# A change to a kernel

A Trainium2 kernel in Tile. Each change is traced through the code before it is run; then its result is given, and at the end why.

## The inputs

From the reference program:

~~~python
kernel_name = 'mk_conv_seq_d4_conv_nhwc64_59bde8'
~~~

The reference program's inputs, by name, type and shape:

~~~text
x: float32 [4, 64, 64, 64]
L0_conv_Wq: float32 [64, 64]
L0_conv_bq: float32 [64]
L0_conv_Wk: float32 [64, 64]
L0_conv_bk: float32 [64]
L0_conv_Wv: float32 [64, 64]
L0_conv_bv: float32 [64]
L0_conv_gamma: float32 [1]
L1_conv_w_theta: float32 [64, 8]
L1_conv_w_phi: float32 [64, 8]
L1_conv_w_g: float32 [64, 32]
L1_conv_w_o: float32 [32, 64]
L1_conv_b_o: float32 [64]
L1_conv_u_theta: float32 [8]
L1_conv_u_phi: float32 [8]
L1_conv_u_g: float32 [32]
L1_conv_u_o: float32 [64]
L1_conv_sigma: float32 []
L2_conv_gn_w: float32 [64]
L2_conv_gn_b: float32 [64]
L2_conv_Wq: float32 [64, 64]
L2_conv_bq: float32 [64]
L2_conv_Wk: float32 [64, 64]
L2_conv_bk: float32 [64]
L2_conv_Wv: float32 [64, 64]
L2_conv_bv: float32 [64]
L2_conv_Wp: float32 [64, 64]
L2_conv_bp: float32 [64]
L3_conv_gamma: float32 [64]
L3_conv_beta: float32 [64]
L3_conv_wq: float32 [64, 64]
L3_conv_bq: float32 [64]
L3_conv_wk: float32 [64, 64]
L3_conv_bk: float32 [64]
L3_conv_wv: float32 [64, 64]
L3_conv_bv: float32 [64]
L3_conv_wp: float32 [64, 64]
L3_conv_bp: float32 [64]
~~~

## The kernel

This version passes the check below. Parts that the changes do not touch are left out, as marked.

~~~python
from contextlib import ExitStack
import concourse.bass as bass
import concourse.tile as tile
from concourse import mybir
from concourse.bass import ds
from concourse.masks import make_identity
FP = mybir.dt.float32
I32 = mybir.dt.int32
AF = mybir.ActivationFunctionType
ALU = mybir.AluOpType
AX = mybir.AxisListType
PSUM = bass.MemoryType.PSUM
SUM_MIN, SUM_MAX = 1e-25, 1e30
def general_path(tc: tile.TileContext, a: dict, out: bass.AP):
    ctx = ExitStack()
    with ctx:
        nc = tc.nc
        x = a["x"]
        B, H, W, C = x.shape
        N = H * W
        P = 128
        NB = N // P
        CH = 1024
        NCH = N // CH
        const = ctx.enter_context(tc.tile_pool(name="const", bufs=1))
        small = ctx.enter_context(tc.tile_pool(name="small", bufs=4))
        xin_p = ctx.enter_context(tc.tile_pool(name="xin", bufs=2))
        xa_p = ctx.enter_context(tc.tile_pool(name="xa", bufs=2))
        qk_p = ctx.enter_context(tc.tile_pool(name="qk", bufs=1))
        v_p = ctx.enter_context(tc.tile_pool(name="v", bufs=2))
        p_p = ctx.enter_context(tc.tile_pool(name="p", bufs=9))
        pt_p = ctx.enter_context(tc.tile_pool(name="pt", bufs=3))
        o_p = ctx.enter_context(tc.tile_pool(name="o", bufs=2))
        ps_s = ctx.enter_context(tc.tile_pool(name="ps_s", bufs=2, space=PSUM))
        ps_t = ctx.enter_context(tc.tile_pool(name="ps_t", bufs=2, space=PSUM))
        ps_o = ctx.enter_context(tc.tile_pool(name="ps_o", bufs=2, space=PSUM))
        def s_tile():
            return ps_s.tile([P, CH], FP, tag="s", name="s")
        def t_tile():
            return ps_t.tile([P, 512], FP, tag="t", name="t")
        def o_tile():
            return ps_o.tile([P, 512], FP, tag="o", name="o")
        def load_x(b):
            t = xin_p.tile([P, NB, C], FP, tag="xin", name="xin")
            half = NB // 2
            src = x[b].rearrange("h w c -> (h w) c").rearrange("(t p) c -> p t c", p=P)
            nc.sync.dma_start(t[:, :half, :], src[:, :half, :])
            nc.sync.dma_start(t[:, half:, :], src[:, half:, :])
            return t
        xin = load_x(0)
        def ctile(shape, name):
            return const.tile(shape, FP, tag=name, name=name)
        def column(dst, src):
            nc.scalar.dma_start(dst, src.rearrange("(c o) -> c o", o=1))
        def rows(dst, src):
            nc.scalar.dma_start(dst, src.partition_broadcast(dst.shape[0]))
# ... lines 57 to 70 left out
        def twice(name, src):
            t = ctile([C, 2, C], name)
            for i in range(2):
                nc.scalar.dma_start(t[:, i, :], src)
            return t.rearrange("p i f -> p (i f)")
        def column_twice(name, src):
            t = ctile([P, 1], name)
            for i in range(2):
                column(t[i * C : (i + 1) * C, :], src)
            return t
# ... lines 81 to 132 left out
            def col(name):
                return ctile([r, 1], f"{name}_{n}")
            def inverse_norm(dst, squares):
                nc.scalar.activation(dst, squares, AF.Sqrt)
                nc.vector.tensor_scalar(dst, dst, 1e-12, None, ALU.add)
                nc.vector.reciprocal(dst, dst)
# ... lines 139 to 171 left out
        def scores(dst, q, blk, k, c, kk, step):
            for i in range(2):
                r = slice(i * step, i * step + kk)
                nc.tensor.matmul(
                    dst[:, ds(i * 512, 512)],
                    q[r, ds(blk * P, P)],
                    k[r, ds(c * CH + i * 512, 512)],
                    start=True, stop=True,
                )
        def project(dst, w, rhs, m, evacuate):
            for c in range(NCH):
                s = s_tile()
                for i in range(2):
                    nc.tensor.matmul(
                        s[:m, ds(i * 512, 512)], w, rhs[:, ds(c * CH + i * 512, 512)],
                        start=True, stop=True,
                    )
                evacuate(c, dst, s)
        def biased(bias):
            def evacuate(c, dst, s):
                if c % 2 == 0:
                    nc.vector.tensor_scalar(dst[:, ds(c * CH, CH)], s, bias, None, ALU.add)
                else:
                    nc.scalar.activation(dst[:, ds(c * CH, CH)], s, AF.Identity, bias=bias)
            return evacuate
        def values(v, w, bias, rhs):
            for g in range(NB // 8):
                t = t_tile().rearrange("p (i f) -> p i f", f=C)
                for i in range(8):
                    nc.tensor.matmul(t[:, i, :], rhs[:, ds((g * 8 + i) * P, P)], w, start=True, stop=True)
                nc.vector.tensor_tensor(
                    v[:, g * 8 : g * 8 + 8, 0:C], t, bias.unsqueeze(1).to_broadcast([P, 8, C]), ALU.add
                )
        def attention(q, k, v, kk, step, nch, d, group, finish):
# ... lines 206 to 209 left out
            def stage_s(u):
                blk, c = divmod(u, nch)
                if c == 0:
                    nms[blk] = small.tile([P, nch], FP, tag=f"nm{nch}", name="nm")
                s = s_tile()
                scores(s, q, blk, k, c, kk, step)
                return s
            def stage_exp(u, s):
                blk, c = divmod(u, nch)
                nm = nms[blk]
                nc.vector.tensor_reduce(nm[:, c : c + 1], s, AX.X, ALU.max, negate=True)
                p = p_p.tile([P, CH], FP, tag="p", name="p")
                nc.scalar.activation(p, s, AF.Exp, bias=nm[:, c : c + 1])
                return p
            def stage_t(u, p):
                pt = pt_p.tile([P, 8, P], FP, tag="pt", name="pt")
                for h in range(2):
                    t = t_tile().rearrange("p (i f) -> p i f", f=P)
                    for i in range(4):
                        nc.tensor.transpose(t[:, i, :], p[:, ds((4 * h + i) * P, P)], ident)
                    if h == 0:
                        nc.vector.tensor_copy(pt[:, 0:4, :], t)
                    else:
                        nc.scalar.copy(pt[:, 4:8, :], t)
                return pt
# ... lines 235 to 248 left out
            def combine(blk, o):
# ... lines 250 to 252 left out
                if i == 0:
                    on[g] = o_p.tile([P, group, d], FP, tag=f"on{d}", name="on")
                if nch == 1:
                    total = o[:, 0, :]
                else:
                    least = small.tile([P, 1], FP, tag="least", name="least")
                    nc.vector.tensor_reduce(least, nm, AX.X, ALU.min)
                    wgt = small.tile([P, nch], FP, tag="wgt", name="wgt")
                    nc.scalar.activation(wgt, nm, AF.Exp, bias=least, scale=-1.0)
                    ow = small.tile([P, nch, d], FP, tag="ow", name="ow")
# ... lines 263 to 265 left out
                    total = small.tile([P, d], FP, tag="total", name="total")
                    nc.vector.tensor_reduce(total, ow.rearrange("p c f -> p f c"), AX.X, ALU.add)
                rz = small.tile([P, 1], FP, tag="rz", name="rz")
# ... lines 269 to 282 left out
        def transposed(o, d, name):
            t = t_tile()
            for i in range(4):
                nc.tensor.transpose(t[:d, ds(i * P, P)], o[:, i, :], ident)
            oT = o_p.tile([d, 512], FP, tag=name, name=name)
            nc.scalar.copy(oT, t[:d, :])
            return oT
        def big(name):
            return qk_p.tile([P, N], FP, tag=name, name=name)
        def xa(name):
            return xa_p.tile([C, N], FP, tag="xa", name=name)
        def layer0(xin):
# ... lines 295 to 303 left out
            v = v_p.tile([P, NB, C + 1], FP, tag="v", name="v0")
            values(v, wv0, bv0, xT)
            acc = [o_tile(), o_tile(), t_tile(), t_tile()]
            LAG = 6
            ps, vs, nms, zs = {}, {}, {}, {}
            for u in range(NB * NCH + LAG):
                if u < NB * NCH:
                    i, c = divmod(u, NCH)
                    if c == 0:
                        nms[i] = small.tile([P, NCH], FP, tag="nm0", name="nm0")
                        zs[i] = small.tile([P, NCH], FP, tag="z0", name="z0")
# ... lines 315 to 318 left out
                    p = ps[u] = p_p.tile([P, CH], FP, tag="p", name="p")
                    nc.scalar.activation(p, s, AF.Exp, bias=nm[:, c : c + 1], accum_out=z[:, c : c + 1])
                    if c == NCH - 1:
                        least = small.tile([P, 1], FP, tag="least", name="least")
                        nc.vector.tensor_reduce(least, nm, AX.X, ALU.min)
                        wgt = small.tile([P, NCH], FP, tag="wgt", name="wgt")
                        nc.scalar.activation(wgt, nm, AF.Exp, bias=least, scale=-1.0)
                        nc.vector.tensor_tensor(z, z, wgt, ALU.mult)
                        rz = small.tile([P, 1], FP, tag="rz", name="rz")
# ... lines 328 to 330 left out
                        vs[i] = o_p.tile([P, NCH, C], FP, tag="vs", name="vs")
# ... lines 332 to 354 left out
        def layer1(x1):
            q, k = big("q"), big("k")
            def plain(c, dst, s):
                (nc.vector.tensor_copy if c % 2 else nc.scalar.copy)(dst[:64, ds(c * CH, CH)], s[:64, :])
            def pooled(c, dst, s):
                nc.vector.tensor_reduce(
                    dst[:96, ds(c * (CH // 4), CH // 4)].rearrange("p (a b) -> p a b", b=W // 2),
                    s[:96, :].rearrange("p (a i b j) -> p a b i j", i=2, b=W // 2, j=2),
                    AX.XY, ALU.max,
                )
            project(q, wth1, x1, 64, plain)
            project(k, wpg1, x1, 96, pooled)
            M = N // 4
            g = v_p.tile([P, M // P, D2 + 1], FP, tag="g", name="g1")
            nc.gpsimd.memset(g[:, :, D2 : D2 + 1], 1.0)
            t = t_tile().rearrange("p (i f) -> p i f", f=D2)
            for i in range(M // P):
                nc.tensor.transpose(t[:, i, :], k[64:96, ds(i * P, P)], ident[64:96, 64:96])
            nc.vector.tensor_copy(g[:, :, 0:D2], t[:, 0 : M // P, :])
            x2 = xa("x2")
            def finish(i, o):
                oT = transposed(o, D2 + 1, "oT1")
                cols = ds(i * 512, 512)
                t = t_tile()
                nc.tensor.matmul(t[:C, :], wo1, oT, start=True, stop=True)
                nc.vector.scalar_tensor_tensor(
                    x2[:, cols], t[:C, :], sigma1, x1[:, cols], ALU.mult, ALU.add
                )
            attention(q, k, g, D8, 32, 1, D2 + 1, 4, finish)
            return x2
        def inverse_deviation(dst, var, eps):
            nc.vector.tensor_scalar(dst, var, eps, None, ALU.add)
            nc.scalar.activation(dst, dst, AF.Sqrt)
            nc.vector.reciprocal(dst, dst)
        def layer2(x2):
            G = C // 2
            xc, sq = big("q"), big("k")
            grouped = lambda ap: ap.rearrange("p (g r) -> p g r", g=G)
            stat = small.tile([C, G], FP, tag="stat2", name="stat2")
            mean = small.tile([C, G], FP, tag="mean2", name="mean2")
# ... lines 395 to 403 left out
            stat = small.tile([C, G], FP, tag="stat2", name="stat2")
# ... lines 405 to 407 left out
            rstd = small.tile([C, G], FP, tag="rstd2", name="rstd2")
            inverse_deviation(rstd, t[:C, :G], 1e-5)
            fac = small.tile([C, C], FP, tag="fac2", name="fac2")
# ... lines 411 to 422 left out
            v = v_p.tile([P, NB, H + 1], FP, tag="v", name="v2")
# ... lines 424 to 437 left out
            xe = xn.rearrange("p (t r) c -> p r t c", r=2)
            for g in range(NB // 8):
                t = t_tile()
                for r in range(2):
# ... lines 442 to 449 left out
            x2v, x3v = view(x2), view(x3)
            def finish(g, o):
                for r in range(2):
                    t = t_tile()
                    rr = slice(r * C, (r + 1) * C)
                    nc.tensor.matmul(t[:C, :], wp2[rr, :], o[rr, :, 0:H], start=True, stop=True)
                    nc.vector.scalar_tensor_tensor(
                        x3v[:, r, 8 * g : 8 * g + 8, :], t[:C, :].rearrange("p (t c) -> p t c", c=H), bp2,
                        x2v[:, r, 8 * g : 8 * g + 8, :], ALU.add, ALU.add,
                    )
            attention(q, k, v, H, H, NCH, H + 1, 8, finish)
            return x3
        def layer3(x3, dst):
            h, sq = xa("h3"), big("k")
            stat = small.tile([C, 1], FP, tag="stat3", name="stat3")
# ... lines 465 to 467 left out
            mean = small.tile([C, 1], FP, tag="mean3", name="mean3")
            nc.vector.tensor_copy(mean, t[:C, 0:1])
            nc.vector.tensor_scalar(h, x3, mean, None, ALU.subtract)
            stat = small.tile([C, 1], FP, tag="stat3", name="stat3")
# ... lines 472 to 474 left out
            fac = small.tile([C, 1], FP, tag="fac3", name="fac3")
# ... lines 476 to 481 left out
            v = v_p.tile([P, NB, C + 1], FP, tag="v", name="v3")
            nc.gpsimd.memset(v[:, :, C : C + 1], 1.0)
            values(v, wv3, bv3, h)
            def finish(g, o):
                oT = transposed(o, C + 1, "oT3")
                t = t_tile().rearrange("p (i f) -> p i f", f=C)
                for i in range(4):
                    nc.tensor.matmul(t[:, i, :], oT[:, ds(i * P, P)], wp3, start=True, stop=False)
                    nc.tensor.matmul(
                        t[:, i, :], h[:, ds((g * 4 + i) * P, P)], ident[:C, :C], start=False, stop=True
                    )
                y = o_p.tile([P, 4, C], FP, tag="y", name="y")
                nc.vector.tensor_copy(y, t[:, 0:4, :])
                nc.sync.dma_start(dst[:, g * 4 : g * 4 + 4, :], y)
            attention(q, k, v, C, C, NCH, C + 1, 4, finish)
        nc.vector.tensor_scalar(wq3, wq3, 0.125, None, ALU.mult)
        nc.vector.tensor_scalar(bq3, bq3, 0.125, None, ALU.mult)
# ... lines 499 to 504 left out
def fast_path(tc: tile.TileContext, a: dict, out: bass.AP, bad, read_flag):
    nc = tc.nc
    x = a["x"]
    B, H, W, C = x.shape
    N = H * W
    P = 128
    W2 = W // 2
    S = N // 2
    NC = S // 512
    NB = N // P
    D8, D2 = C // 8, C // 2
    MID, ALONE, LATE, END = range(4)
    ctx = ExitStack()
    ctx.enter_context(tc.manual_schedule())
    pool = lambda name, bufs, **kw: ctx.enter_context(tc.tile_pool(name=name, bufs=bufs, **kw))
    const, small = pool("const", 1), pool("small", 2)
    x_p, p_p, z_p, o_p = pool("x", 13), pool("p", 14), pool("z", 2), pool("o", 2)
    ps_s, ps_a = pool("ps_s", 2, space=PSUM), pool("ps_a", 4, space=PSUM)
    s_tile = lambda: ps_s.tile([P, 1024], FP, tag="s", name="s")
    acc_tile = lambda: ps_a.tile([P, 512], FP, tag="a", name="acc")
    x_tile = lambda name: x_p.tile([P, S], FP, tag="x", name=name)
    p_tile = lambda: p_p.tile([P, 1024], FP, tag="p", name="p")
    o_tile = lambda name: o_p.tile([P, 512], FP, tag=name, name=name)
    half = lambda i: slice(i * C, (i + 1) * C)
    quarter = lambda q: slice(q * 32, q * 32 + 32)
    chunk = lambda c: ds(c * 512, 512)
    wide = lambda j: ds(j * 1024, 1024)
    every = slice(0, P)
    def tokens(ap):
        return ap.rearrange("(k r) (i w) c -> r w k i c", r=4, i=2)
    def load_x(st, parts=((slice(None), lambda r, i: nc.sync.dma_start),)):
        if "xin" not in st:
            st["xin"] = x_tile("xin").rearrange("p (k i c) -> p k i c", i=2, c=C)
        t = st["xin"]
        src = tokens(x[st["b"]])
        for ks, queue in parts:
            for r in range(4):
                for i in range(2):
                    queue(r, i)(t[r * W2 : (r + 1) * W2, ks, i, :], src[r, :, ks, i, :])
    def ctile(shape, name):
        return const.tile(shape, FP, tag=name, name=name)
    load = [nc.scalar.dma_start, nc.sync.dma_start]
    def column(name, src, reps=2):
        t = ctile([P, 1], name)
        n = P // reps
        for i in range(reps):
            load[0](t[i * n : (i + 1) * n, :], src.rearrange("(c o) -> c o", o=1))
        return t
    def rows(dst, src):
        load[0](dst, src.partition_broadcast(dst.shape[0]))
    def diagonal(name, src):
        t = ctile([P, P], name)
        nc.gpsimd.memset(t, 0.0)
        for i in range(2):
            load[0](t[half(i), half(i)], src)
        return t
    def fourfold(name, src):
        t = ctile([P, P], name)
        for i in range(2):
            for j in range(2):
                load[0](t[half(i), half(j)], src)
        return t
# ... lines 567 to 569 left out
    def load_bias(n, bq):
        load[0](form[n][1], bq.rearrange("(c o) -> c o", o=1))
    def load_form(n, at, wq, wk):
        w, b = scratch[:, at : at + P].rearrange("p (j f) -> p j f", j=2), scratch[0:C, at + P : at + P + 1]
        load[0](w[0:C, 0, :], wq)
        load[-1](w[0:C, 1, :], wk)
        form[n] = w, b, scratch[0:C, at + P + 1 : at + 3 * P + 1].rearrange("p (j f) -> p j f", j=2)
    idle = scratch[:, 12 * P : 16 * P]
    nc.vector.memset(idle, 0.0)
    def keep_busy(n):
        for _ in range(n):
            nc.tensor.matmul(s_tile()[:, 0:256], idle[:, 0:P], idle[:, 0:256], start=True, stop=True)
# ... lines 582 to 595 left out
    def twice(dst, src):
        for i in range(2):
            load[0](dst[half(i), :], src)
    def form_transposes(n, t):
        w, b, wT = form[n]
        for j in range(2):
            nc.tensor.transpose(t[0:C, ds(j * C, C)], w[0:C, j, :], ident[0:C, 0:C])
        for i in range(2):
            nc.vector.tensor_copy(wT[:, :, half(i)], t[0:C, 0 : 2 * C].rearrange("p (j f) -> p j f", j=2))
    def form_product(n, t):
        nc.tensor.matmul(t, form[n][2][:, 0, :], form[n][2][:, 1, :], start=True, stop=True)
    def form_bias(n, t):
        nc.tensor.matmul(t, form[n][2][:, 1, :], form[n][1], start=True, stop=True)
    def form_scaled(n, i, t, factor):
        nc.vector.tensor_scalar(blocks[n][i], t, factor, None, ALU.mult)
# ... lines 611 to 615 left out
    NCHECK = B * (NB + 2 * 16 + 2 * NC * 16)
    all_z, all_r = ctile([P, NCHECK], "all_z"), ctile([P, NCHECK], "all_r")
    checks = [0]
    def check_columns(n):
        i = checks[0]
        checks[0] += n
        return all_z[:, i : i + n], all_r[:, i : i + n]
    minus_half = ctile([P, W2], "minus_half")
    nc.gpsimd.memset(minus_half, -0.5)
    def inverse_root(dst, src, steps=0):
        n = src.shape[-1]
        nc.gpsimd.tensor_tensor(dst, src, minus_half[:, 0:n], ALU.pow)
        yield from [MID] * steps
        t = small.tile([P, W2], FP, tag="newton", name="newton")[:, 0:n]
        nc.vector.tensor_tensor(t, dst, dst, ALU.mult)
        nc.vector.tensor_tensor(t, t, src, ALU.mult)
        nc.vector.tensor_scalar(t, t, -0.5, 1.5, ALU.mult, ALU.add)
        nc.vector.tensor_tensor(dst, dst, t, ALU.mult)
    now = [0]
    due, before, urgent = {}, {}, []
    later = []
    flag = []
    back = {"gen": iter(()), "at": None, "credit": 0.0, "tempo": 1.0, "alone": -1}
    def background(tempo, *phases):
        def pieces():
            for ph in phases:
                yield from ph
        assert back["at"] is None
        back.update(gen=pieces(), credit=0.0, tempo=tempo)
        back["at"] = next(back["gen"], None)
    def drain():
        while back["at"] is not None:
            while urgent:
                urgent.pop(0)[1]()
            back["at"] = next(back["gen"], None)
    def ready(place):
        at = back["at"]
        if place == LATE and back["alone"] == now[0]:
            return False
        return back["credit"] >= 1.0 and (at == place or place == MID and at == ALONE)
    def urgent_now():
        return urgent and urgent[0][0] <= now[0]
    def advance(place):
        if place == MID and urgent_now():
            back["alone"] = now[0]
            urgent.pop(0)[1]()
        elif ready(place):
            if back["at"] == ALONE:
                back["alone"] = now[0]
            back["credit"] -= 1.0
            back["at"] = next(back["gen"], None)
    def step(first=None):
        back["credit"] = min(back["credit"] + back["tempo"], 3.0)
        for f in before.pop(now[0], ()):
            f()
        if first is not None:
            first()
        work = due.pop(now[0], [])
        for n, f in enumerate(work[:2]):
            if n == 1:
                advance(MID)
            split = n == 1 and ready(LATE)
            f(lambda: advance(LATE)) if split else f()
        for f in work[2:]:
            f()
        if len(work) < 2:
            advance(MID)
            advance(LATE)
        passes = list(later)
        later.clear()
        for f in passes:
            f()
        advance(END)
        now[0] += 1
    def until(st, *names):
        while not all(n in st for n in names):
            yield MID
    def parts(within, whole):
        if within is None or whole:
            yield slice(0, 512)
            if within is not None:
                within()
        else:
            yield slice(0, 256)
            within()
            yield slice(256, 512)
    def banks(on):
        if on == "both" and now[0] < 2:
            bank = [acc_tile(), acc_tile()]
            return bank, bank
        s = s_tile()
        bank = [s[:, chunk(i)] for i in range(2)]
        return bank if on == "both" else s, bank
    def evacuate(on, dst, src, bias=None):
# ... lines 710 to 722 left out
    def project(on, dst, w, rhs, bias=None, exchanged=False):
        for j in range(NC // 2):
            yield MID
            s, bank = banks(on)
            for i in range(2):
                for e in range(2):
                    nc.tensor.matmul(
                        bank[i][half(e), :], w[half(i), half(e)],
                        rhs[half(i), chunk(2 * j + (1 - e if exchanged else e))], start=True, stop=True,
                    )
            evacuate(on, dst[:, wide(j)], s, bias)
    def swapped(name, t):
        o = x_tile(name)
        for i in range(2):
            nc.sync.dma_start(o[half(i), :], t[half(1 - i), :])
        return o
# ... lines 739 to 754 left out
    def transposed(on, st):
        xin = st.pop("xin")
        xT = st["x"] = x_tile("xT")
        for g in range(2):
            yield MID
            s, bank = banks(on)
            for i in range(8):
                nc.tensor.transpose(bank[i // 4][:, ds(i % 4 * P, P)], xin[:, g * 8 + i, :, :].rearrange("p i c -> p (i c)"), ident)
            evacuate(on, xT[:, wide(g)], s)
    def load_blocks(st):
        st["xin"] = t = x_tile("xin")
        src = x[st["b"]].rearrange("h (i w) (q c) -> i q w h c", i=2, q=2)
        for i in range(2):
            for q in range(2):
                nc.sync.dma_start(t[quarter(2 * i + q), :].rearrange("p (h c) -> p h c", c=32), src[i, q])
    def transposed_blocks(st):
        xin = st.pop("xin")
        xT = st["x"] = x_tile("xT")
        for g in range(2):
            yield MID
            nc.vector.transpose(xT[:, wide(g)], xin[:, wide(g)])
    def before0(on, st):
        yield from transposed_blocks(st)
        q = x_tile("q")
        yield from project(on, q, blocks[0][0], st["x"], blocks[0][1])
        st["q"] = q, swapped("q_swapped", q)
        st["v"] = x_tile("v").rearrange("p (j f) -> p j f", f=C)
        yield from values(st["v"], wv0, st["x"], bv0)
    def first_queries(st):
        st["q"] = x_tile("q"), x_tile("q_swapped")
        st["v"] = x_tile("v").rearrange("p (j f) -> p j f", f=C)
        A, col = blocks[0]
        st["todo"] = [project("both", q, A, st["x"], col, exchanged=n == 1) for n, q in enumerate(st["q"])]
        for g in st["todo"]:
            next(g)
        yield from first_half(st)
    def first_half(st):
        for g in st["todo"]:
            yield MID
            next(g)
    def second_half(st, v):
        yield from values(v, wv0, st["x"], bv0)
        for g in st.pop("todo"):
            yield MID
            for _ in g:
                pass
    def layer0(st):
        q, k, v = st.pop("q"), st["x"], st.pop("v")
        pairs = NB * NC // 2
        acc, ps, zs, scaled = {}, {}, {}, {}
        zsum, rz = check_columns(NB)
        def queries(m, i, e):
            c, n = divmod(m // 2, 4)
            return q[(c + i) % 2][half(i), ds(c // 2 * 1024 + m % 2 * 512 + n * P + e * C, C)]
        def first(u):
            m, c = divmod(u, NC)
            if c == 0:
                zs[m] = small.tile([P, NC], FP, tag="z0", name="z0")
            s = s_tile()
            for i in range(2):
                for e in range(2):
                    nc.tensor.matmul(
                        s[half(e), chunk(i)], queries(m, i, e), k[half(i), chunk(c)], start=True, stop=True
                    )
            p = ps[u] = p_tile()
            z = zs[m][:, c : c + 1]
            if back["at"] in (LATE, END):
                nc.scalar.activation(p, s, AF.Exp)
                nc.vector.tensor_reduce(z, p, AX.X, ALU.add)
            else:
                nc.scalar.activation(p, s, AF.Exp, accum_out=z)
            if c == NC - 1:
                nc.vector.tensor_reduce(zsum[:, m : m + 1], zs.pop(m), AX.X, ALU.add)
                nc.vector.reciprocal(rz[:, m : m + 1], zsum[:, m : m + 1])
        def scale(t):
            vs = scaled[t] = z_p.tile([P, C], FP, tag="vs", name="vs", bufs=1)
            for e in range(2):
                if 0 <= t - e < pairs:
                    m = 2 * (t - e) // NC
                    nc.scalar.activation(
                        vs[half(e), :], v[half(e), m, :], AF.Copy, scale=rz[half(e), m : m + 1]
                    )
        def add(t, e, n, vs, cols):
            if 0 <= t < pairs:
                m, c = divmod(2 * t + n, NC)
                if m == 0 and e == 0 and c not in acc:
                    acc[c] = acc_tile()
                for i in range(2):
                    nc.tensor.matmul(
                        acc[c][half(i), cols], vs[half(e), :], ps[2 * t + n][half(e), chunk(i)][:, cols],
                        start=(m == 0 and e == 0), stop=(m == NB - 1 and e == 1),
                    )
                    yield
        def adds(t, n, within=None):
            for cols in parts(within, t * 2 < NC or t >= pairs - NC // 2):
                lower, upper = add(t, 0, n, scaled[t], cols), add(t - 1, 1, n, scaled[t], cols)
                for row_tile in (lower, upper) * 3:
                    next(row_tile, None)
            if n == 1:
                del scaled[t]
                for u in (2 * t - 2, 2 * t - 1):
                    ps.pop(u, None)
        def finish(cs):
            xT = st["x"]
            for c in cs:
                nc.vector.scalar_tensor_tensor(xT[:, chunk(c)], acc.pop(c), gamma0, xT[:, chunk(c)], ALU.mult, ALU.add)
            if not acc:
                st["done0"] = True
        start = now[0]
        for t in range(pairs + 1):
            g = start + t + 3
            before.setdefault(g, []).append(lambda t=t: scale(t))
            due.setdefault(g, []).extend([lambda *within, t=t, n=n: adds(t, n, *within) for n in range(2)])
        for g, cs in ((2, (0, 1)), (3, (2, 3))):
            due[start + pairs + g].append(lambda cs=cs: finish(cs))
        for t in range(pairs):
            step(lambda: (first(2 * t), first(2 * t + 1)))
        return start + pairs + 4
    def layer1(on, st, bank):
        yield from until(st, "done0")
        x1 = st["x"]
        th = x_tile("th")
        yield MID
        s = s_tile()
        for j in range(2):
            for e in range(2):
                for i in range(2):
                    q = 2 * e + (i ^ j)
                    nc.tensor.matmul(
                        s[quarter(q), chunk(i)], wth1[half(i), quarter(q)], x1[half(i), chunk(2 * j + e)],
                        start=True, stop=True,
                    )
        evacuate(on, th[:, wide(0)], s)
        M = N // 4
        NK = M // P
        rest = x_tile("pg")
        pgs = rest[:, 0 : M // 2], rest[:, M // 2 : M]
        g = rest[:, M : M + NK * 32].rearrange("p (k f) -> p k f", f=32)
        for j in range(NC // 2):
            yield MID
            s = s_tile()
            for i in range(2):
                for d in range(2):
                    nc.tensor.matmul(
                        s[half(d), chunk(i)], wpg1[half(i), :], x1[half(i), chunk(2 * j + d)], start=True, stop=True
                    )
            nc.vector.tensor_reduce(
                pgs[0][:, ds(j * 256, 256)].rearrange("p (a b) -> p a b", b=16),
                s.rearrange("p (a i b j) -> p a b i j", i=2, b=16, j=2), AX.XY, ALU.max,
            )
        for d in range(2):
            nc.sync.dma_start(pgs[1][half(d), :], pgs[0][half(1 - d), :])
        yield MID
        s = s_tile()
        for n in range(NK // 2):
            nc.tensor.transpose(s[:, ds(n * P, P)], pgs[0][:, ds(n * P, P)], ident)
        by_key = s[:, 0:512].rearrange("p (k f) -> p k f", f=C)
        nc.vector.tensor_copy(g[:, :, 0:24], by_key[:, :, 8:32])
        nc.vector.tensor_copy(g[:, :, 24:32], by_key[:, :, 40:48])
        yield MID
        ps, accs, zaccs, os = {}, {}, {}, {}
        def scores(j, k):
            ss = [s_tile() for e in range(2)]
            n, d = divmod(k, 2)
            for m in range(2):
                for e in range(2):
                    for i in range(2):
                        r = slice((2 * e + i) * 32, (2 * e + i) * 32 + D8)
                        nc.tensor.matmul(
                            ss[e][half(m), chunk(i)], pgs[0 if e == d else 1][r, ds(n * P + m * C, C)],
                            th[r, chunk(i ^ j)], start=True, stop=True,
                        )
            ps[j, k] = pk = [p_tile() for e in range(2)]
            for e in range(2):
                nc.scalar.activation(pk[e], ss[e], AF.Exp)
            if k == 0:
                return lambda: None
            if k == 1:
                zaccs[j] = x_tile("zacc1").rearrange("p (e f) -> p e f", e=2)
            zs = [ps[j, 0][e] if k == 1 else zaccs[j][:, e, :] for e in range(2)]
            def accumulate():
                for e in range(2):
                    nc.vector.tensor_tensor(zaccs[j][:, e, :], zs[e], pk[e], ALU.add)
            return accumulate
        def add(j, k):
            if k == (NK - 1 if bank else 0):
                os[j] = o_tile("o1")
            if k == 0 and bank:
                accs[j] = acc_tile()
            acc = accs[j] if bank else s_tile()[:, 0:512]
            for q in range(4):
                nc.tensor.matmul(
                    acc[quarter(q), :], g[:, k, :], ps[j, k][q // 2][:, chunk(q % 2)],
                    start=(k == 0 or not bank), stop=(k == NK - 1 or not bank),
                )
            if k > 0:
                del ps[j, k]
            if k == 1:
                del ps[j, 0]
            if not bank and k > 0:
                nc.vector.tensor_tensor(os[j], os[j], acc, ALU.add)
            elif not bank or k == NK - 1:
                nc.scalar.copy(os[j], acc)
        def normalise(j):
            zsums = small.tile([P, 4 * 16], FP, tag="zsums1", name="zsums1")
            for e in range(2):
# ... lines 961 to 964 left out
                nc.vector.tensor_reduce(zsums[:, ds(e * 32, 32)], t.rearrange("p (n k) -> p n k", k=32), AX.X, ALU.add)
            del zaccs[j]
            yield MID
            s = s_tile()
# ... lines 969 to 984 left out
        def last(j):
            s = s_tile()
            for e in range(2):
                for i in range(2):
                    nc.tensor.matmul(s[half(i), chunk(e)], wo1[half(e), half(i ^ j)], os[j][half(e), :], start=True, stop=True)
            del os[j]
            nc.vector.scalar_tensor_tensor(x1[:, wide(j)], s, bo1, x1[:, wide(j)], ALU.add, ALU.add)
        def finish(j):
            yield from normalise(j)
            yield MID
            yield ALONE
            last(j)
        todo = [(j, k) for j in range(2) for k in range(NK)]
        for n in range(len(todo) + 1):
# ... lines 999 to 1002 left out
            if n:
                if not bank:
                    yield END
                elif n == len(todo):
                    yield LATE
                add(*todo[n - 1])
            if accumulate and bank:
                later.append(accumulate)
            elif accumulate:
                accumulate()
        if bank:
            for j in range(2):
                yield from finish(j)
        else:
            ends = [finish(j) for j in range(2)]
            at = [next(end) for end in ends]
            while at[0] is not None:
                if at[0] == ALONE:
                    yield ALONE
                    at[0] = next(ends[0], None)
                yield at[1]
                at = [at[0] if at[0] != at[1] else next(ends[0], None), next(ends[1], None)]
        st["done1"] = True
    blocked = lambda t: t.rearrange("p (b f) -> p b f", f=32)
# ... lines 1027 to 1040 left out
    def divide(dst, t, r):
        n = r.shape[-1]
        nc.vector.tensor_tensor(dst, blocked(t), r.unsqueeze(2).to_broadcast([P, n, 32]), ALU.mult)
    def turn(o, zsums, spread):
        t = o_tile("turned") if spread is None else p_tile()[:, 0:512]
        r = sums(zsums)[1]
        nc.vector.transpose(t, o)
        if spread is None:
            divide(blocked(t), t, r)
            return t
        u = o_tile("turned")
        split = lambda t: t.rearrange("p (j n f) -> p j n f", n=2, f=32)
        r = r.rearrange("p (j n) -> p j n", n=2).unsqueeze(3).to_broadcast([P, 8, 2, 32])
        nc.vector.tensor_tensor(u.rearrange("p (n j f) -> p j n f", n=2, f=32), split(t), r, ALU.mult)
        return spread(u)
    def attention(st, last, not_before, name, final=None, spread=None):
        q, k, v = st.pop("q"), st.pop("k"), st.pop("v")
        ps, accs, zaccs, zsums, os = {}, {}, {}, {}, {}
        pairs = NC * NB // 2
        def first(u):
            c, j = divmod(u, NB)
            s = s_tile()
            for i in range(2):
                for e in range(2):
                    nc.tensor.matmul(
                        s[half(e), chunk(i)], k[(j + i) % 2][half(i), ds(j // 2 * P + e * C, C)], q[half(i), chunk(c)],
                        start=True, stop=True,
                    )
            p = ps[u] = p_tile()
            nc.scalar.activation(p, s, AF.Exp)
            if j == 1:
                zaccs[c] = z_p.tile([P, 1024], FP, tag="zacc", name="zacc")
            if j >= 1:
                p0 = ps[u - 1] if j == 1 else zaccs[c]
                add = lambda: nc.vector.tensor_tensor(zaccs[c], p0, p, ALU.add)
                later.append(add) if j % 2 or urgent_now() or ready(MID) else add()
            if j == NB - 1:
                later.append(lambda: turn_blocks(c))
        def turn_blocks(c):
            t = p_tile()
            nc.vector.transpose(t, zaccs.pop(c))
            def sum_blocks():
                zsums[c] = small.tile([P, 32], FP, tag="zsums", name="zsums")
                nc.vector.tensor_reduce(zsums[c], t.rearrange("p (n k) -> p n k", k=32), AX.X, ALU.add)
            later.append(sum_blocks)
        def then(u, within=None):
            c, j = divmod(u, NB)
            if j == 0:
                accs[c] = [acc_tile() for _ in range(2)]
            p = ps.pop(u)
            for cols in parts(within, j in (0, NB - 1)):
                for e in range(2):
                    for i in range(2):
                        nc.tensor.matmul(
                            accs[c][e][half(i), cols], v[half(e), j, :], p[half(e), chunk(i)][:, cols],
                            start=(j == 0), stop=(j == NB - 1),
                        )
            if c == NC - 1 and j == NB - 1 and final is not None:
                final(accs.pop(c), zsums.pop(c))
            elif j == NB - 1:
                o = os[c] = o_tile("o")
                acc = accs.pop(c)
                nc.scalar.copy(o, acc[0])
                nc.vector.tensor_tensor(o, o, acc[1], ALU.add)
                urgent.append((now[0] + 2, lambda: os.update({c: turn(os[c], zsums.pop(c), spread)})))
                end = now[0] + (4 if spread is None else 6)
                urgent.append((end, lambda: last(c, os.pop(c))))
                if c == NC - 1:
                    urgent.append((end, lambda: st.update({name: True})))
        start = now[0]
        for t in range(pairs):
            g = max(start + t + 2, not_before + t // 2)
            due.setdefault(g, []).extend([lambda *within, u=u: then(u, *within) for u in (2 * t, 2 * t + 1)])
        for t in range(pairs):
            step(lambda: (first(2 * t), first(2 * t + 1)))
        return 0
    def summed(dst, w, src):
        n = src.shape[-1]
        s = s_tile()
        for i in range(2):
            for e in range(2):
                nc.tensor.matmul(s[half(e), ds(i * 512, n)], w[half(i), half(e)], src[half(i), :], start=True, stop=True)
        nc.vector.tensor_reduce(dst, s.rearrange("p (i n) -> p n i", i=2)[:, 0:n, :], AX.X, ALU.add)
    def before2(on, st):
        x2 = st["x"]
        G = H // 2
        xc, xn = x_tile("xc"), x_tile("xn")
        grouped = lambda ap: ap.rearrange("p (g r) -> p g r", r=S // G)
        small_tile = lambda name: small.tile([P, G], FP, tag=name, name=name)
# ... lines 1130 to 1157 left out
        fac = small.tile([P, G, 2], FP, tag="fac2", name="fac2")
# ... lines 1159 to 1163 left out
        for i in range(4):
# ... lines 1165 to 1169 left out
            )
        del xc, xcv
        q, k = x_tile("q"), x_tile("k")
        for g in range(W2 // 8):
            yield MID
            s = s_tile()
            for n in range(4):
                a, e = divmod(n, 2)
                for i in range(2):
                    for f in range(2):
# ... lines 1180 to 1183 left out
            for j, t in enumerate((q, k)):
                nc.vector.tensor_tensor(
                    t[:, chunk(g)].rearrange("p (n c) -> p n c", c=C),
                    s.rearrange("p (n j c) -> p n j c", j=2, c=C)[:, :, j, :],
                    bqk2[:, j, :].unsqueeze(1).to_broadcast([P, 8, C]), ALU.add,
# ... lines 1189 to 1193 left out
        for g in range(2):
            yield MID
            s = s_tile()
            for i in range(2):
                for e in range(2):
                    nc.tensor.matmul(
                        s[half(e), chunk(i)], wv2[half(i), :], xe[half(i), e, 2 * g : 2 * g + 2, :],
                        start=True, stop=True,
                    )
            for i in range(2):
                nc.vector.tensor_tensor(
                    v[:, 2 * g : 2 * g + 2, i, :, :], s[:, chunk(i)].rearrange("p (g n h) -> p g n h", g=2, h=H),
                    bv2.unsqueeze(1).unsqueeze(1).to_broadcast([P, 2, 4, H]), ALU.add,
                )
    def layer2(st, not_before):
        xv = st["x"].rearrange("p (h g j f) -> p g j f h", h=H, j=4, f=2)
        def spread(t):
            o = o_tile("residual")
            for f in range(2):
                for m in range(2):
                    for n in range(2):
                        nc.sync.dma_start(o[quarter(2 * f + n), ds(m * 256, 256)], t[quarter(2 * f + m), ds(n * 256, 256)])
            return o
# ... lines 1217 to 1232 left out
    def before3(on, st):
        yield from until(st, "done2")
        h = st["x"]
        col = lambda name: small.tile([P, 1], FP, tag=name, name=name)
        stat = small.tile([P, 2], FP, tag="stat3", name="stat3")
        sums, mean = col("sums3"), col("mean3")
# ... lines 1239 to 1246 left out
        stat = small.tile([P, 2], FP, tag="stat3", name="stat3")
        for i in range(2):
# ... lines 1249 to 1252 left out
            else:
                nc.vector.tensor_tensor(sq[:, wide(i)], h[:, wide(i)], h[:, wide(i)], ALU.mult)
                nc.vector.tensor_reduce(stat[:, i : i + 1], sq[:, wide(i)], AX.X, ALU.add)
        del sq
        yield MID
        sums = col("sums3")
# ... lines 1259 to 1273 left out
    def layer3(st, not_before):
        h = st.pop("x"), st["k"][1]
        dst = out[st["b"]].rearrange("(j e b) (i w) (q f) -> j e b i w q f", e=2, b=16, i=2, q=2)
        def residual(c):
            t = o_tile("residual")
            for e in range(2):
                nc.vector.transpose(t[half(e), :], h[0 if e == c % 2 else 1][half(e), chunk(c // 2 * 2 + e)])
            return t
        def store(c, t, rows, queues):
            for n in range(4):
                e, q = divmod(n, 2)
                queues[n % len(queues)](
                    dst[c // 2, e, rows, c % 2, :, q, :].rearrange("b w f -> w b f"), blocked(t[quarter(n), :])[:, rows, :]
                )
        def last(c, t):
            nc.vector.tensor_tensor(t, t, residual(c), ALU.add)
            store(c, t, slice(0, 16), [nc.sync.dma_start])
        def final(acc, zsums):
            z_columns, r_columns = sums(zsums)
            rest_in_range(z_columns, r_columns)
            t = o_tile("turned")
            parts = [slice(m * 256, m * 256 + 256) for m in range(2)]
            os = [o_tile("o")[:, 0:256] for _ in parts]
            for o, cols in zip(os, parts):
                nc.scalar.copy(o, acc[0][:, cols])
            for m, (o, cols) in enumerate(zip(os, parts)):
                nc.vector.tensor_tensor(o, o, acc[1][:, cols], ALU.add)
                nc.vector.transpose(t[:, cols], o)
                if m == 0:
                    set_bad = count_bad()
                divide(blocked(t[:, cols]), t[:, cols], r_columns[:, m * 8 : m * 8 + 8])
                if m == 0:
                    set_bad()
                nc.vector.tensor_tensor(t[:, cols], t[:, cols], kept[0][:, cols], ALU.add)
            flag.append(read_flag())
            for m in range(2):
                store(NC - 1, t, slice(m * 8, m * 8 + 8), [nc.sync.dma_start, nc.scalar.dma_start])
        kept = []
        ends = st["b"] == B - 1
        if ends:
            before.setdefault(now[0] + NC * NB // 2 - 8, []).append(lambda: later.append(lambda: kept.append(residual(NC - 1))))
        return attention(st, last, not_before, "done3", final if ends else None)
    def alone(*phases):
        background(1.0, *phases)
        drain()
    s0, s1, s2, s3 = state
    def rest(phase):
        yield MID
        yield from phase
# ... lines 1323 to 1386 left out
    at = 10 * C
# ... lines 1388 to 1398 left out
    def constants():
# ... lines 1400 to 1425 left out
        row_sum = small.tile([P, 1], FP, tag="row_sum", name="row_sum")
# ... lines 1427 to 1433 left out
        def inverse_norm(dst, squares):
            t = columns("squares")
            nc.vector.tensor_scalar(t, squares, 1e-37, None, ALU.max)
            yield from inverse_root(dst, t, 1)
            nc.vector.tensor_tensor(dst, dst, t, ALU.mult)
            nc.vector.tensor_scalar(dst, dst, 1e-12, None, ALU.add)
            nc.vector.reciprocal(dst, dst)
        columns = lambda name: small.tile([P, 4], FP, tag=name, name=name)
# ... lines 1442 to 1483 left out
    def pause(n):
        yield from [MID] * n
    def loads(st):
        yield MID
        load_blocks(st)
# ... lines 1489 to 1523 left out
    def most_in_range():
        assert checks[0] == NCHECK - count
        for i, (seen, bound) in enumerate(((all_z, SUM_MAX), (all_r, 1.0 / SUM_MIN))):
            seen = seen[:, 0 : NCHECK - count]
            nc.vector.tensor_scalar(seen, seen, bound, None, ALU.is_le)
            nc.vector.tensor_reduce(in_range[:, count + i : count + i + 1], seen, AX.X, ALU.min)
    def rest_in_range(z, r):
        assert checks[0] == NCHECK
        nc.gpsimd.tensor_scalar(in_range[:, 0:count], z, SUM_MAX, None, ALU.is_le)
        nc.gpsimd.tensor_scalar(in_range_r, r, 1.0 / SUM_MIN, None, ALU.is_le)
        nc.gpsimd.tensor_tensor(in_range[:, 0:count], in_range[:, 0:count], in_range_r, ALU.mult)
    def count_bad():
        nc.vector.tensor_reduce(least, in_range, AX.X, ALU.min)
        t = acc_tile()
        nc.tensor.matmul(t[0:1, 0:1], least, ones[:, 0:1], start=True, stop=True)
        return lambda: nc.vector.tensor_scalar(bad, t[0:1, 0:1], -1.0, float(P), ALU.mult, ALU.add)
# ... lines 1540 to 1546 left out
def conv_seq_kernel(tc: tile.TileContext, a: dict, out: bass.AP):
    nc = tc.nc
    with tc.tile_pool(name="flag", bufs=1) as flag:
        bad = flag.tile([1, 1], I32, name="bad")
        n_bad = fast_path(tc, a, out, bad, lambda: nc.values_load(
            bad[0:1, 0:1], min_val=0, max_val=128, skip_runtime_bounds_check_because="it is a count of 128 partitions"
        ))
        with tc.If(n_bad > 0):
            general_path(tc, a, out)
_INS = [
# ... lines 1557 to 1564 left out
def kernel(**inputs):
# ... lines 1566 to 1572 left out
    for name in _INS:
# ... lines 1574 to 1577 left out
        args[name] = nc.dram_tensor(
# ... lines 1579 to 1581 left out
    out = nc.dram_tensor("out_0_dram", shape, FP, kind="ExternalOutput").ap()
# ... lines 1583 to 1587 left out
~~~

## The check

Each version is built for the chip and then run in the instruction-level simulator with its race detector on. The run must end, and the outputs must be finite and agree with the reference within bounds. A version can fail by a data race, a semaphore race, a deadlock, NaN or inf, wrong values, a read of memory that it has not written, or a refusal by the build. The simulator fills memory that was never written with NaN and refuses most reads of bytes that still belong to an earlier tile. Tile gives a tile its slot at its first write; tiles of one tag take their slots in the order in which the code first writes them, while other ready work may be reordered; a deadlock over slots is found when the kernel is built.

## Change 1, to the kernel above

~~~diff
--- before.py
+++ after.py
@@ -827,33 +827,29 @@
                 nc.vector.tensor_reduce(zsum[:, m : m + 1], zs.pop(m), AX.X, ALU.add)
                 nc.vector.reciprocal(rz[:, m : m + 1], zsum[:, m : m + 1])
         def scale(t):
+            m = 2 * t // NC
             vs = scaled[t] = z_p.tile([P, C], FP, tag="vs", name="vs", bufs=1)
-            for e in range(2):
-                if 0 <= t - e < pairs:
-                    m = 2 * (t - e) // NC
-                    nc.scalar.activation(
-                        vs[half(e), :], v[half(e), m, :], AF.Copy, scale=rz[half(e), m : m + 1]
-                    )
-        def add(t, e, n, vs, cols):
-            if 0 <= t < pairs:
-                m, c = divmod(2 * t + n, NC)
-                if m == 0 and e == 0 and c not in acc:
-                    acc[c] = acc_tile()
-                for i in range(2):
-                    nc.tensor.matmul(
-                        acc[c][half(i), cols], vs[half(e), :], ps[2 * t + n][half(e), chunk(i)][:, cols],
-                        start=(m == 0 and e == 0), stop=(m == NB - 1 and e == 1),
-                    )
-                    yield
+            nc.scalar.activation(vs, v[:, m, :], AF.Copy, scale=rz[:, m : m + 1])
+        def add(t, e, n, cols):
+            m, second = divmod(2 * t, NC)
+            c = (second + 2 * e) % NC + n
+            if c not in acc:
+                acc[c] = acc_tile()
+            for i in range(2):
+                nc.tensor.matmul(
+                    acc[c][half(i), cols], scaled[t][half(e), :], ps[NC * m + c][half(e), chunk(i)][:, cols],
+                    start=(m == 0 and not second), stop=(m == NB - 1 and second > 0),
+                )
+                yield
         def adds(t, n, within=None):
             for cols in parts(within, t * 2 < NC or t >= pairs - NC // 2):
-                lower, upper = add(t, 0, n, scaled[t], cols), add(t - 1, 1, n, scaled[t], cols)
-                for row_tile in (lower, upper) * 3:
-                    next(row_tile, None)
+                for row_tiles in zip(add(t, 0, n, cols), add(t, 1, n, cols)):
+                    pass
             if n == 1:
                 del scaled[t]
-                for u in (2 * t - 2, 2 * t - 1):
-                    ps.pop(u, None)
+                if t % 2:
+                    for u in range(2 * t - 2, 2 * t + 2):
+                        ps.pop(u)
         def finish(cs):
             xT = st["x"]
             for c in cs:
@@ -861,15 +857,14 @@
             if not acc:
                 st["done0"] = True
         start = now[0]
-        for t in range(pairs + 1):
+        for t in range(pairs):
             g = start + t + 3
             before.setdefault(g, []).append(lambda t=t: scale(t))
             due.setdefault(g, []).extend([lambda *within, t=t, n=n: adds(t, n, *within) for n in range(2)])
-        for g, cs in ((2, (0, 1)), (3, (2, 3))):
-            due[start + pairs + g].append(lambda cs=cs: finish(cs))
+        due[start + pairs + 2].append(lambda: finish((0, 2, 1, 3)))
         for t in range(pairs):
             step(lambda: (first(2 * t), first(2 * t + 1)))
-        return start + pairs + 4
+        return start + pairs + 3
     def layer1(on, st, bank):
         yield from until(st, "done0")
         x1 = st["x"]
~~~

### Trace

1. Hunks in order.
 - `scale`: one ACT activation over all of `vs` (`z_p`, tag "vs", bufs=1) with `m = 2 * t // NC`, instead of two half-partition ones.
 - `add`: new index `c`, new `ps` key, moved `start`/`stop`, no range guard; touches the four `acc` PSUM banks (tag "a").
 - `adds`: both row tiles now belong to the same `t`, walked by `zip`; `ps` entries are popped four at a time on odd `t`.
 - Schedule: `range(pairs)` instead of `pairs + 1`; one `finish((0, 2, 1, 3))` at `start + pairs + 2`; the return value falls from `+4` to `+3`.

2. Sizes. `transposed` indexes `xin[:, g * 8 + i]` up to 15, and `W2` times four fills 128 partitions, so H = W = 64, N = 4096, S = 2048, NC = 4, NB = 32, pairs = 64. Tile `ps[u]` holds m = u // 4, c = u % 4, with partitions as (e, 64 queries) and columns as (i, 512).

3. Does each (m, e, c) get added exactly once? `m, second = divmod(2 * t, NC)` and `c = (second + 2 * e) % NC + n`.
 - t=0: m=0, second=0. e=0 takes c=0,1; e=1 takes c=2,3.
 - t=1: m=0, second=2. e=0 takes c=2,3; e=1 takes c=0,1.
 - t=30: m=15, second=0, so ps[60], ps[61] for e=0 and ps[62], ps[63] for e=1.
 - t=63: m=31, second=2. e=0 takes ps[126], ps[127]; e=1 takes ps[124], ps[125].

 Every m gets eight (e, c) combinations over two values of t, none repeated. The sum is complete.

4. Are `start` and `stop` right per bank? `start=(m == 0 and not second)` is true only at t=0, where e=0 opens banks 0 and 1 while e=1 opens 2 and 3. Each bank gets it once on half(0) and once on half(1). The Trainium skill (PSUM) says first_mm clears the bank on the quadrants written only, so the i=1 matmul leaves the i=0 half's bits alone. At t=1 all four banks are entered with start False, on bits already set. `parts` gives the whole 512 columns for t=0 and 1, so no 256-column slice carries a start that would clear its neighbour. `stop` holds at m=31, second=2, which is t=63, the last write to each bank. Numerically sound.

5. Does `zip` drop a matmul? Each generator issues two matmuls with a yield after each. The third `next` ends the e=0 generator, and zip stops with e=1 parked after its second yield, both its matmuls already issued. Issue order is lower i=0, upper i=0, lower i=1, upper i=1, as before.

6. Do two row tiles meet in one bank? PSUM's page warns that writes of different row tiles into one bank × quadrant collide. Adjacent pairs in the new stream are banks (0,2), (1,3), then (2,0), (3,1). The old stream had lower at `(2t+n) % 4` and upper at `(2(t-1)+n) % 4`, which are the same numbers. For t=0, n=1 into t=1, n=0 the stream is upper on 3, then lower on 2: distinct. Bank 2 returns under the other row tile only after the four n=1 matmuls on banks 1 and 3, plus the next step's scores. TensorE's page says matmuls start and complete in program order; the closest reuse distance is not shortened against the old sequence, although t=0 now has an upper stream too, itself on separate banks.

7. Are the exps present when read? At even t, e=1 reads ps[2t+2+n], one pair ahead. `first(2t+2)` is issued at step start+t+1 and `adds(t)` at start+t+3. For t=62 these are ps[126], ps[127], made at start+63 and read at start+65. Present.

8. Is `rz` ready for both halves? `rz[:, m]` is written when c == 3, u = 4m+3, step start+2m+1. The earliest `scale` for that m is t=2m, at start+2m+3. Both halves of the column come from one full-partition reciprocal. The e=1 half of `v[:, m, :]` is read one step earlier than before, at the same step as the e=0 half. The lines of `values` are left out, so how the halves are filled is not printed; in `before0` they precede the layer, and e=0 had this same deadline. The activation's operands are [128, 64] SBUF with a [128, 1] scale, legal for ScalarE.

9. Can `vs` with one buffer stall? `scale(t)` at step t+3 needs scaled[t-1] released: its last readers, the n=1 matmuls of `adds(t-1)`, were issued in the preceding step. The generator that `zip` leaves parked has issued both its matmuls, so it adds no later read of that `vs`. One `vs` is alive at a time.

10. The "p" pool has 14 slots. At odd t before the pop, pairs t-1..t+3 are alive: 10 tiles, then 6. At even t, pairs t..t+3: 8 before and after. The old code had 10, then 8. The new count never exceeds it. `ps.pop(u)` without a default: t=1 pops 0..3, t=63 pops 124..127, all present. The last readers of those keys are t-1 and t, so none goes early.

11. The "a" pool has 4 slots. All four are now first written at start+3, formerly two there and two at start+4. A preceding attention issues its last `then` at its start+65, which is the new start+1 (unless `not_before` is large), and evacuates there. Could the first batch still hold slots? `banks` hands out acc tiles while `now[0] < 2`, and a suspended `project` generator keeps `bank`. If Python references delay release, `second_half` must resume them in time; its `values` length and the driver lines are left out. The old code already needed two slots at step 3 and four at step 4, so the margin narrows by one step at most. This stays a residual doubt, not a finding.

12. Handover at the end. `due[start + pairs + 2]` exists because t=63 has g = start+66. `finish` is third in that list and runs from `work[2:]`, after both adds. With the returned start+67 as `not_before`, attention's t=0 and t=1 land at start+67, one step after `finish` is issued, taking two of four freed slots. PE waits on DVE reads issued earlier, and those wait only on earlier matmuls: no cycle. Their exps come from start+64 and start+65.

13. `done0` is set at start+66, after all of `xT`'s updates; layer1 resumes at the next MID. The final `scale`, holding `v`, has already run in that step, the same relation as before. Order (0, 2, 1, 3) matches the allocation order in step 3, and `acc` empties, so `done0` is set.

14. Weighing. Coverage, flags, bank alternation, slot counts and the handover all close on printed lines. The riskiest new access is the e=1 read of ps[2t+2+n] with `start` on banks 2 and 3, closed by the `t + 3` offset in `g`. The remaining risk is slot pressure in "a" at step 3 of the first batch, a possible deadlock resting on unseen lines. The forecast is that the version passes.

Verdict before the run: it passes the check (chance of passing: 84 in 100).

### Result

The version passed the check. It also gave the right result on a Trainium2 chip.

## Why change 1 passed

A near version failed with a data race:

~~~text
PsumBankConflict: PSUM bank conflict (core 0): PE WRITE(acc_408) and the earlier PE WRITE(acc_408) both use PSUM bank 7, partitions 0-31, and nothing orders them: the earlier instruction is PE instruction #130 and engine PE is only synchronized with PE instructions through #124. PSUM collision: two Tensor Engine matmuls from different row tiles (stationary operands at SBUF partitions 64 and 0, tiling mode 64x64) write the same PSUM bank quadrant (partitions 0-63 and 0-63) without ordering. The PE array runs different row tiles of one tiling mode concurrently; on trn2 this is NRT error 1004 (PSUM_COLLISION) at 4 or more fp32 columns per matmul and silently wrong sums at 1-2 columns.
[cut]
~~~

From that version to this one:

~~~diff
--- before.py
+++ after.py
@@ -827,26 +827,28 @@
                 nc.vector.tensor_reduce(zsum[:, m : m + 1], zs.pop(m), AX.X, ALU.add)
                 nc.vector.reciprocal(rz[:, m : m + 1], zsum[:, m : m + 1])
-        def scale(m):
-            vs = scaled[m] = z_p.tile([P, C], FP, tag="vs", name="vs")
+        def scale(t):
+            m = 2 * t // NC
+            vs = scaled[t] = z_p.tile([P, C], FP, tag="vs", name="vs", bufs=1)
             nc.scalar.activation(vs, v[:, m, :], AF.Copy, scale=rz[:, m : m + 1])
         def add(t, e, n, cols):
-            m, c = divmod(2 * t + n, NC)
+            m, second = divmod(2 * t, NC)
+            c = (second + 2 * e) % NC + n
             if c not in acc:
                 acc[c] = acc_tile()
             for i in range(2):
                 nc.tensor.matmul(
-                    acc[c][half(i), cols], scaled[m][half(e), :], ps[2 * t + n][half(e), chunk(i)][:, cols],
-                    start=(m == 0 and e == n), stop=(m == NB - 1 and e != n),
+                    acc[c][half(i), cols], scaled[t][half(e), :], ps[NC * m + c][half(e), chunk(i)][:, cols],
+                    start=(m == 0 and not second), stop=(m == NB - 1 and second > 0),
                 )
                 yield
         def adds(t, n, within=None):
             for cols in parts(within, t * 2 < NC or t >= pairs - NC // 2):
-                for row_tiles in zip(add(t, 0, n, cols), add(t, 1, 1 - n, cols)):
+                for row_tiles in zip(add(t, 0, n, cols), add(t, 1, n, cols)):
                     pass
             if n == 1:
-                for u in (2 * t, 2 * t + 1):
-                    ps.pop(u)
-                if t % (NC // 2) == NC // 2 - 1:
-                    del scaled[2 * t // NC]
+                del scaled[t]
+                if t % 2:
+                    for u in range(2 * t - 2, 2 * t + 2):
+                        ps.pop(u)
         def finish(cs):
             xT = st["x"]
@@ -858,9 +860,7 @@
         for t in range(pairs):
             g = start + t + 3
-            if t % (NC // 2) == 0:
-                before.setdefault(g, []).append(lambda m=2 * t // NC: scale(m))
+            before.setdefault(g, []).append(lambda t=t: scale(t))
             due.setdefault(g, []).extend([lambda *within, t=t, n=n: adds(t, n, *within) for n in range(2)])
-        for g, cs in ((1, (0, 1)), (2, (2, 3))):
-            due[start + pairs + g].append(lambda cs=cs: finish(cs))
+        due[start + pairs + 2].append(lambda: finish((0, 2, 1, 3)))
         for t in range(pairs):
             step(lambda: (first(2 * t), first(2 * t + 1)))
~~~

The easiest break is two row tiles, `scaled[t][half(0)]` and `scaled[t][half(1)]`, writing one accumulator bank unordered. The PSUM page and the message both state the rule: different row tiles may not write one bank and quadrant at once.

The near version paired `add(t, 0, n, cols)` with `add(t, 1, 1 - n, cols)`. For t=0, n=0 wrote lower to bank 0 and upper to bank 1; n=1 then wrote lower to bank 1 and upper to bank 0. Only `advance(MID)` may issue other work between them, and the adds themselves brought no wait, since both read one `scaled[m]`. The message reports `acc_408`, partitions 0-63, stationary partitions 64 and 0, synchronised only through #124. It names no t or n; this swap is the likely pair.

Here `c = (second + 2 * e) % NC + n` gives lower 0, upper 2, then lower 1, upper 3: inside one t no bank changes row tile. Banks swap only at the next t. There `vs = scaled[t] = z_p.tile([P, C], FP, tag="vs", name="vs", bufs=1)` makes ScalarE wait for every matmul reading the old `vs`, and TensorE wait for the new one. That round trip orders the swap. The earlier passing kernel had the same per-t `scale(t)` with `bufs=1` and the same two disjoint bank pairs per t.

The trace in hindsight. Step 6 found the right hazard and its bank pairs (0,2), (1,3), (2,0), (3,1) recount correctly, but it closed the swap between t by distance, program order and likeness to the old stream. None of these is the synchronisation the PSUM page demands. Step 9 quoted the one-buffer `vs` only as a stall risk and missed that it supplies the ordering. Step 14 then ranked the read of `ps[2t+2+n]` as riskiest. Step 8 leaned on the left-out `values`, step 11 on left-out driver lines; the pass settles step 11's slot deadlock and the race for this build, and the chip result was right.

To carry over. When a change reorders accumulating matmuls from two row tiles of one tiling mode, list which row tile writes each bank and quadrant and, wherever a bank and quadrant changes row tile, name the wait or explicit drain between them, here the semaphore round trip of the single `vs` buffer rewritten per t. Issue distance is not such an ordering.
